# A change to a kernel

A Trainium2 kernel in raw Bass for eight cores. Each change is traced through the code before it is run; then its result is given, and at the end why.

## The inputs

From the reference program:

~~~python
kernel_name = 'mk_adj_resnorm_d2_adj_r2_e01957'
_drawn_inputs = setup_inputs
def setup_inputs(seed: int=0):
    np.random.seed(seed)
    _w = jnp.asarray
    def _rec_inputs():
        import jax
        import jax.numpy as jnp
        _gk = jax.random.key(seed)
        x = -0.0002928 + 1 * jax.random.normal(jax.random.fold_in(_gk, 1), (2048, 512), jnp.float32)
        _a = jax.random.bernoulli(jax.random.fold_in(_gk, 2), 0.000976562, (2048, 2048))
        _a = jnp.logical_or(_a, jnp.swapaxes(_a, -1, -2))
        _a = jnp.logical_or(_a, jnp.eye(2048, dtype=bool))
        _af = _a.astype(jnp.float32)
        adj = _af
        return (x, adj)
    x, adj = _rec_inputs()
    def _L0_gnn_setup():
        import jax, jax.numpy as jnp
        import numpy as np
        N = 2048
        D_IN = 512
        H = 16
        DH = D_IN // H
        ALPHA = 0.2
        MASK_VAL = -65500.0
        key = jax.random.key(seed)
        ks = jax.random.split(key, 7)
        x = jax.random.normal(ks[0], (N, D_IN), dtype=jnp.float32)
        adj = jax.random.randint(ks[1], (N, N), 0, 2).astype(jnp.float32)
        s = 1.0 / np.sqrt(D_IN)
        W_seq = jax.random.normal(ks[2], (D_IN, D_IN), dtype=jnp.float32) * s
        a1 = jax.random.normal(ks[3], (DH,), dtype=jnp.float32) / np.sqrt(DH)
        a2 = jax.random.normal(ks[4], (DH,), dtype=jnp.float32) / np.sqrt(DH)
        W_out = jax.random.normal(ks[5], (D_IN, D_IN), dtype=jnp.float32) * s
        b_out = jax.random.normal(ks[6], (D_IN,), dtype=jnp.float32) * 0.01
        return {'x': x, 'adj': adj, 'W_seq': W_seq, 'a1': a1, 'a2': a2, 'W_out': W_out, 'b_out': b_out}
    _L0_gnn_all = _L0_gnn_setup()
    _L0_gnn_in = {k: v for k, v in _L0_gnn_all.items() if k in ('W_seq', 'a1', 'a2', 'W_out', 'b_out')}
    del _L0_gnn_all
    def _L1_gnn_setup():
        import jax, jax.numpy as jnp
        import numpy as np
        N = 4096
        IN_FEATURES = 512
        OUT_FEATURES = 512
        key = jax.random.key(seed)
        k_x, k_adj, k_w, k_b = jax.random.split(key, 4)
        x = jax.random.normal(k_x, (N, IN_FEATURES), dtype=jnp.float32)
        adj = jax.random.uniform(k_adj, (N, N), dtype=jnp.float32)
        stdv = 1.0 / np.sqrt(OUT_FEATURES)
        weight = jax.random.uniform(k_w, (IN_FEATURES, OUT_FEATURES), dtype=jnp.float32, minval=-stdv, maxval=stdv)
        bias = jax.random.uniform(k_b, (OUT_FEATURES,), dtype=jnp.float32, minval=-stdv, maxval=stdv)
        return {'x': x, 'adj': adj, 'weight': weight, 'bias': bias}
    _L1_gnn_all = _L1_gnn_setup()
    _L1_gnn_in = {k: v for k, v in _L1_gnn_all.items() if k in ('weight', 'bias')}
    del _L1_gnn_all
    return {'x': x, 'adj': adj, 'L0_gnn_W_seq': _L0_gnn_in['W_seq'], 'L0_gnn_a1': _L0_gnn_in['a1'], 'L0_gnn_a2': _L0_gnn_in['a2'], 'L0_gnn_W_out': _L0_gnn_in['W_out'], 'L0_gnn_b_out': _L0_gnn_in['b_out'], 'L1_gnn_weight': _L1_gnn_in['weight'], 'L1_gnn_bias': _L1_gnn_in['bias']}
def setup_inputs(seed=0):
    import zlib
    import numpy as np
    out = dict(_drawn_inputs(seed))
    spreads = {}
    factors = {'L0_gnn_b_out': 3.896, 'L1_gnn_bias': 3.878}
    for name, (base, spread) in spreads.items():
        noise = np.random.default_rng([zlib.crc32(name.encode()), seed]).standard_normal(out[name].shape)
        drawn = base * np.exp(spread * noise) if base else spread * noise
        out[name] = jnp.asarray(drawn.astype(out[name].dtype))
    for name, factor in factors.items():
        out[name] = (out[name] * factor).astype(out[name].dtype)
    return out
~~~

## The kernel

This version passes the check below. Parts that the changes do not touch are left out, as marked.

~~~python
import numpy as np
import concourse.bass as bass
from concourse import mybir
from contextlib import ExitStack
P = 128
N = 2048
D = 512
H = 16
DH = D // H
T = N // P
KC = D // P
CORES = 8
OWN = N // CORES
OT = OWN // P
# ... lines 15 to 17 left out
RT = NR // P
# ... lines 19 to 28 left out
LONG = RT
SETS = RT + 1
BUFFERS = 4
ROW = N + K
ORDER = [0, 1, LONG] + list(range(2, RT))
FIRST_MIXED = 3
SUMS = 3
# ... lines 36 to 48 left out
HALVED = (0, 1, 2)
ROWS = 5
LONG_ROW = RT % ROWS
CB = BLOCK * P
# ... lines 53 to 62 left out
STEEP = 2.0 ** 40
UP = 64.0
# ... lines 65 to 70 left out
PARTS = ((0, 0), (0, 1), (1, 0))
fp32, fp16 = mybir.dt.float32, mybir.dt.float16
# ... lines 73 to 76 left out
def spread(ap, shape):
    return ap.to_broadcast(shape)
# ... lines 79 to 81 left out
    def sb(self, name, shape, dt):
        return self.ctx.enter_context(self.nc.sbuf_tensor(name, shape, dt))
    def pb(self, name, shape, dt):
        return self.ctx.enter_context(self.nc.psum_tensor(name, shape, dt))
    def sem(self, name):
        if (self.stage, name) not in self.sems:
            taken = self.again.pop() if self.again else self.nc.alloc_semaphore(f"{self.stage}_{name}")
            self.sems[self.stage, name] = taken
        return self.sems[self.stage, name]
# ... lines 91 to 97 left out
        self.idb = r.sb("idb", [P, P], fp16)
        self.w16 = [[r.sb(f"w_{m}{w}", [P, KC, D], fp16) for w in ("h", "l")] for m in ("out", "gcn")]
        self.bias = r.sb("bias", [P, 2, D], fp32)
        self.x1 = r.sb("x1_own", [P, OT, D], fp32)
# ... lines 102 to 116 left out
        self.before = r.sb("before", [P, P], fp16)
# ... lines 118 to 128 left out
        self.xr = self.aux[:, :, 0:D]
# ... lines 130 to 133 left out
        self.aux_listed_in = r.sem("aux_listed_in")
# ... lines 135 to 150 left out
def prepare(nc, kept, lists, io):
    with ExitStack() as ctx:
        r = Room(nc, ctx, "prepare", io)
        sb, pb, sem = r.sb, r.pb, r.sem
        sc = kept.sc
        xs, rows, idx = lists.xs, lists.rows, lists.idx
        xp = [sb(f"x{w}", [P, KC, 2, CB], fp16) for w in ("h", "l")]
# ... lines 158 to 188 left out
        before = lists.before
# ... lines 190 to 253 left out
        x_split = sem("x_split")
# ... lines 255 to 292 left out
        def _(sp):
# ... lines 294 to 323 left out
        def _(pool):
# ... lines 325 to 403 left out
        def _(act):
# ... lines 405 to 425 left out
            def count(t):
# ... lines 427 to 483 left out
        def _(dve):
            def x_low(b, parts=(0, 1)):
                halves = np.split(np.arange(CB), 2 if b in HALVED else 1)
# ... lines 487 to 598 left out
            nc.vector.scalar_tensor_tensor(wp16[1][:, :, D:WX], wa[:], UP, wp16[0][:, :, D:WX], ALU.mult,
                                           ALU.subtract).then_inc(wa_split, 1)
# ... lines 601 to 634 left out
            nc.vector.tensor_tensor(behind[:], lists.own_place[:], own_list[:, :, K], ALU.subtract).then_inc(list_step, 1)
# ... lines 636 to 638 left out
            nc.vector.tensor_tensor(chosen[:], spread(lists.one_to_eight[:][:, None, :], [P, 2 * CHUNKS[0], K]),
                                    spread(behind[:][:, :, None], [P, 2 * CHUNKS[0], K]), ALU.is_equal).then_inc(list_step, 1)
# ... lines 641 to 662 left out
        def _(pe):
            def x_tile(x, k, t):
                return xp[x][:, k, t // BLOCK % 2, t % BLOCK * P:(t % BLOCK + 1) * P]
            def project(t):
                b = t // BLOCK
                pe.wait_ge(x_split, splits(b) + 1 if b in HALVED and t % BLOCK < BLOCK // 2 else splits(b + 1))
# ... lines 669 to 763 left out
def attend_lists(nc, kept, lists, io):
    with ExitStack() as ctx:
        r = Room(nc, ctx, "lists", io)
        sb, pb, sem = r.sb, r.pb, r.sem
        nodes, idx = lists.nodes, lists.idx
        wh, wl = kept.w16[0]
# ... lines 770 to 779 left out
        top_s = sb("top_s", [P, SETS, H], fp32)
        scores16 = sb("scores16", [P, 2, SETS, 2, H], fp16)
# ... lines 782 to 786 left out
        rec = sb("rec", [P, 2, 2, H], fp32)
        ht = sb("ht", [P, 2, D], fp32)
        hp = sb("hp", [P, 2, 2, D], fp16)
        h_t = sb("h_t", [P, 2, 2, KC, P], fp16)
        y = sb("y", [P, 2, D], fp32)
# ... lines 792 to 797 stand in the diff
        rs = sb("rs", [P, 2, 1], fp32)
        shift = sb("shift", [P, 2, 1], fp32)
        consts = sb("consts", [P, 3], fp32)
        smax = sb("smax", [P, 2 * H], fp32)
        gmx = sb("gmx", [2 * H, 1], fp32)
        grow = sb("grow", [1, 2 * H], fp32)
        x1r = sb("x1r", [P, 2, D], fp32)
        xp = sb("xp", [P, 2, 2, D], fp16)
# ... lines 806 to 809 left out
        pacc = [pb(f"pacc{u}", [P, D], fp32) for u in range(SUMS)]
        scores_bank = pb("scores_bank", [P, BANK], fp32)
        ph = pb("ph", [P, 2, KC, P], fp16)
        pm = pb("pm", [P, D], fp32)
        pg = [pb(f"pg{u}", [P, 2, OWN], fp32) for u in range(2)]
        pden = pm[:, 0:RT * H].rearrange("p (t h) -> p t h", t=RT)
        longer_at = pm[:, RT * H:RT * H + 1]
        pmax = pm[:, RT * H + P:RT * H + 2 * P]
        expanded = scores_bank[:, 0:W * 2 * H].rearrange("p (c a h) -> p c a h", a=2, h=H)
        den = scores_bank[:, W * 2 * H:(W * 2 + SETS) * H].rearrange("p (s h) -> p s h", h=H)
        lists_out = pg[0][:].rearrange("p a n -> p (a n)")[:, 0:2 * W * COLUMNS].rearrange("p (c n) -> p c n", n=COLUMNS)
        long_sums = pacc[ORDER.index(LONG)][:, BANK // 2:BANK // 2 + 2]
        long_list = pacc[ORDER.index(LONG)][:, 0:CHUNKS[LONG] * COLUMNS].rearrange("p (c n) -> p c n", n=COLUMNS)
        turning = [ph[:].rearrange("p w k n -> p (w k) n"),
# ... lines 824 to 865 left out
        h_ready = sem("h_ready")
        h_high = sem("h_high")
        h_split = sem("h_split")
        h_turned = sem("h_turned")
        h_out = sem("h_out")
        mixed = sem("mixed")
        y_ready = sem("y_ready")
        y_neg = sem("y_neg")
        y_exp = sem("y_exp")
        y_elu = sem("y_elu")
        z_ready = sem("z_ready")
        stats_ready = sem("stats_ready")
        var_ready = sem("var_ready")
        consts_set = sem("consts_set")
# ... lines 880 to 885 stand in the diff
        sums_high = sem("sums_high")
        bias_loaded = sem("bias_loaded")
        sums_low = sem("sums_low")
        own_biased = sem("own_biased")
        own_mixed = sem("own_mixed")
# ... lines 891 to 897 left out
        SLOTS = range(SETS + 4)
# ... lines 899 to 901 left out
        own_out = pacc[0:OT]
        def edges_of(n):
            return CHUNKS[ORDER[n]]
# ... lines 905 to 910 left out
        def mixed_in(n):
            if n == FIRST_MIXED:
                return [t for t in range(RT) if ORDER.index(t) < n]
            return [t for t in range(RT) if ORDER.index(t) == n - 1 >= FIRST_MIXED]
        def mixed_later(n):
            return FIRST_MIXED <= n < HELPED[0]
        def bank(n):
# ... lines 918 to 923 stand in the diff
            sp.dma_start(lists.aux[:, 0:OT, :], io["aux"][0:OWN, :].rearrange("(t p) n -> p t n", p=P)
                         ).then_inc(lists.aux_own_in, 16)
            sp.dma_start(kept.bias[:].rearrange("p m n -> p (m n)"), io["biases"]).then_inc(bias_loaded, 16)
            for t in range(OT):
                sp.wait_ge(own_ready, t + 1)
                sp.dma_start(io["out"][t * P:(t + 1) * P, :], y_own[:, t]).then_inc(written, 16)
        @block.gpsimd
        def _(pool):
            def fetch(n):
                for k in range(edges_of(n)):
                    nc.gpsimd.indirect_dma_start(
                        nodes[:, n % BUFFERS, k, :], None, io["table"],
                        bass.IndirectOffsetOnAxis(ap=lists.edges[:, BASE[ORDER[n]] + k:BASE[ORDER[n]] + k + 1], axis=0)
# ... lines 937 to 942 left out
            def rstd(t):
                u = t % 2
                pool.wait_ge(var_ready, t + 1)
                if t >= 2:
                    pool.wait_ge(x1_ready, 2 * (t - 1))
                nc.gpsimd.tensor_tensor(ve[:, u], mv[:, u, 1:2], consts[:, 0:1], ALU.add).then_inc(rstd_step, 1)
                nc.gpsimd.tensor_tensor(neg[:, u], mv[:, u, 0:1], consts[:, 2:3], ALU.mult).then_inc(rstd_step, 1)
                pool.wait_ge(rstd_step, 3 * t + 1)
                nc.gpsimd.tensor_tensor(rs[:, u], ve[:, u], consts[:, 1:2], ALU.pow).then_inc(rstd_step, 1)
                pool.wait_ge(rstd_step, 3 * t + 3)
                nc.gpsimd.tensor_tensor(shift[:, u], neg[:, u], rs[:, u], ALU.mult).then_inc(rstd_ready, 1)
# ... lines 954 to 966 left out
            for n in range(SETS + RSTD_AT + 1):
                if n < SETS:
# ... lines 969 to 973 left out
                    elif ORDER[n] >= OT:
                        pool.wait_ge(listed_chunks, (1, 3, 4)[(ORDER[n] - OT) // 2])
                    fetch(n)
                for t in mixed_in(n - RSTD_AT):
# ... lines 978 to 980 left out
                if n == SETS + 2:
                    pool.wait_ge(x_split, OT)
                    for t in range(OT):
                        nc.gpsimd.tensor_tensor(kept.x1[:, t], kept.x1[:, t], kept.bias[:, 1, :], ALU.add).then_inc(own_biased, 1)
# ... lines 985 to 990 left out
        def _(act):
            def edge_exp(n):
# ... lines 993 to 995 left out
                nc.scalar.activation(el[:, n % 2, 0:edges_of(n)], es[:, n % 2, 0:edges_of(n)], ACT.Exp).then_inc(e_exp, 1)
            def keep_rows(s):
                j, c = TURNS.index(s), CHUNKS[s]
                act.wait_ge(rows_turned, j + 1)
                nc.scalar.activation(edge_rows[:, BASE[s]:BASE[s] + c, :], turning[j % 2][:, 0:c, :], ACT.Copy).then_inc(rows_ready, 1)
            def x1_high(t):
                u = t % 2
# ... lines 1003 to 1031 stand in the diff
            keep_rows(3)
            edge_exp(0)
            keep_rows(LONG)
            for n in SLOTS:
                if n - 1 == ORDER.index(LONG):
                    act.wait_ge(set_summed, n)
                    nc.scalar.activation(part[:, 0], bank(n - 1)[:], ACT.Copy).then_inc(part_high, 1)
                if mixed_later(n - 1):
                    for t in mixed_in(n - 1)[:-1]:
                        elu_exp(t)
                    for t in mixed_in(n):
                        high(t)
                    edge_exp(n + 1)
                    for t in mixed_in(n - 2):
                        x1_high(t)
# ... lines 1047 to 1052 stand in the diff
                    for t in mixed_in(n - 1):
                        elu_exp(t)
                for t in mixed_in(n):
                    high(t)
                if n < SETS:
                    for t in mixed_in(n - 1):
                        elu_exp(t)
                for t in early[:1]:
                    turned(t)
                if n + 1 < SETS:
# ... lines 1063 to 1068 left out
                if n == 1:
                    act.wait_ge(lists.aux_own_in, 16)
                    act.wait_ge(lists.aux_listed_in, 16 * (RT - OT))
                    act.wait_ge(long_masked, 1)
                    nc.scalar.activation(lists.from_own, lists.al, ACT.Copy).then_inc(al_high, 1)
                for t in mixed_in(n - 2):
                    x1_high(t)
                for t in late:
                    turned(t)
            for u in range(2):
# ... lines 1079 to 1082 left out
                nc.scalar.activation(kept.g16[0][:, 2 * u:2 * u + 2], pg[u][:], ACT.Copy).then_inc(sums_high, 1)
        @block.vector
        def _(dve):
            def guards(first, end):
# ... lines 1087 to 1092 left out
                nc.vector.tensor_tensor(top_s[:, first:end], lists.row_scores[:, first:end, 0],
                                        spread(kept.G[:, None, H:2 * H], shape), ALU.add).then_inc(guard_step, 1)
# ... lines 1095 to 1100 left out
                nc.vector.tensor_tensor(kept16[1], at, kept16[0], ALU.subtract).then_inc(guard_step, 1)
# ... lines 1102 to 1109 left out
            def list_chunks(j, first, count, found):
                at = 5 * j
                dve.wait_ge(list_out, j + 1)
                nc.vector.tensor_tensor(behind[:, 0:count], lists.place[:, 0:count], found[:, 0:count, K],
                                        ALU.subtract).then_inc(list_step, 1)
# ... lines 1115 to 1118 left out
                nc.vector.tensor_tensor(chosen[:, 0:count], spread(lists.one_to_eight[:][:, None, :], [P, count, K]),
                                        spread(behind[:, 0:count][:, :, None], [P, count, K]), ALU.is_equal).then_inc(list_step, 1)
                dve.wait_ge(list_step, at + 3)
                nc.vector.tensor_tensor(chosen[:, 0:count], chosen[:, 0:count], found[:, 0:count, 0:K], ALU.mult).then_inc(list_step, 1)
                dve.wait_ge(list_step, at + 4)
                nc.vector.tensor_reduce(column[:, 0:count], chosen[:, 0:count], AX.X, ALU.add).then_inc(list_step, 1)
# ... lines 1125 to 1143 left out
            def edge_low(n):
                u, c = n % 2, edges_of(n)
                dve.wait_ge(e_leaky, n + 1)
                nc.vector.tensor_tensor(es[:, u, 0:c], es[:, u, 0:c], expanded[:, 0:c, 1], ALU.subtract).then_inc(e_low, 1)
            def weigh(n, k):
# ... lines 1149 to 1151 left out
                nc.vector.tensor_tensor(at, at, spread(el[:, n % 2, k, :][:, :, None], [P, H, DH]),
                                        ALU.mult).then_inc(weighed, 1)
            def den_sum(t):
                if t == 0:
                    dve.wait_ge(den_summed, 1)
                    nc.vector.tensor_tensor(long_den[:], pden, spread(lists.unlisted[:][:, :, None], [P, RT, H]),
                                            ALU.add).then_inc(den_out, 1)
                    dve.wait_ge(den_out, 1)
                dve.wait_ge(den_ready, ORDER.index(t) + 1)
                nc.vector.scalar_tensor_tensor(rec[:, t % 2, 0], den[:, t], TINY, long_den[:, t], ALU.max, ALU.add).then_inc(den_added, 1)
            def den_rec(t):
                dve.wait_ge(den_added, t + 1)
                nc.vector.reciprocal(rec[:, t % 2, 1], rec[:, t % 2, 0]).then_inc(rec_made, 1)
            def normalise(t):
# ... lines 1166 to 1186 stand in the diff
                if t < OT:
                    dve.wait_ge(lists.aux_own_in, 16)
                else:
                    dve.wait_ge(lists.aux_listed_in, 16 * (RT - OT))
                if t >= 2:
                    dve.wait_ge(x1_ready, 2 * (t - 1))
                nc.vector.scalar_tensor_tensor(z[:, u], ye[:, u], -1.0, lists.xr[:, t, :], ALU.add,
                                               ALU.add).then_inc(z_ready, 1)
            def stats(t):
                dve.wait_ge(z_ready, t + 1)
                nc.vector.bn_stats(st[:, t % 2], z[:, t % 2]).then_inc(stats_ready, 1)
            def variance(t):
                dve.wait_ge(stats_ready, t + 1)
                nc.vector.bn_aggr(mv[:, t % 2], st[:, t % 2]).then_inc(var_ready, 1)
            def x_last(t):
# ... lines 1202 to 1211 stand in the diff
                                               ALU.is_gt, ALU.mult).then_inc(long_masked, 1)
                dve.wait_ge(long_masked, 1)
                nc.vector.max_index(found2[:], lists.eight_ones[:], lists.rest_ended).then_inc(long_searched, 1)
                dve.wait_ge(long_searched, 1)
                nc.vector.tensor_scalar(valid[:], found2[:, 0:LONG_K], float(N), None, ALU.is_lt).then_inc(long_step, 1)
# ... lines 1217 to 1246 left out
            def part_low(n):
# ... lines 1248 to 1250 left out
                nc.vector.tensor_tensor(den16[:, 1], den[:, LONG], den16[:, 0], ALU.subtract).then_inc(part_split, 1)
                dve.wait_ge(part_high, 1)
                nc.vector.tensor_tensor(part[:, 1], bank(n)[:], part[:, 0], ALU.subtract).then_inc(part_split, 1)
# ... lines 1254 to 1256 left out
            def do(step, tiles):
                for t in tiles:
                    step(t)
# ... lines 1260 to 1272 left out
            for n in SLOTS:
                after, now, norm = mixed_in(n - 1), mixed_in(n), mixed_in(n - 2)
                if n < FIRST_MIXED:
                    if n == 1:
                        guards(OT, SETS)
                    for k in range(edges_of(n)):
                        weigh(n, k)
                    if n < 2:
                        for t in range(*BATCHES[n + 1]):
                            spread_rows(t)
# ... lines 1283 to 1288 stand in the diff
                    do(den_sum, now)
                    do(den_rec, now)
                    do(normalise, now)
                    do(elu, after)
                    do(h_low, now)
                    do(add_x, after)
                    do(stats, after)
                    do(variance, after)
                    do(x_last, norm)
                    do(x_low, norm)
                    continue
                if mixed_later(n - 1):
                    weigh_some(n, 0)
                    do(biased, after[:-1])
# ... lines 1303 to 1311 left out
                    do(elu, after[:-1])
                    do(h_low, now)
                    edge_low(n + 1)
                    do(biased, after[-1:])
# ... lines 1316 to 1352 left out
            for u in range(2):
                dve.wait_ge(sums_high, u + 1)
                nc.vector.tensor_tensor(kept.g16[1][:, 2 * u:2 * u + 2], pg[u][:], kept.g16[0][:, 2 * u:2 * u + 2],
                                        ALU.subtract).then_inc(sums_low, 1)
            dve.wait_ge(own_biased, OT)
            for t in range(OT):
# ... lines 1359 to 1362 left out
                nc.vector.bn_stats(st_own[:, t], z_own[:, t]).then_inc(own_stats, 1)
                dve.wait_ge(own_stats, t + 1)
                nc.vector.bn_aggr(mv_own[:, t], st_own[:, t]).then_inc(own_var, 1)
# ... lines 1366 to 1370 left out
        def _(pe):
            def sum_edges(n, ks):
                last = None
                for k in ks:
# ... lines 1375 to 1377 left out
                    else:
                        pe.wait_ge(last_weighed, HELP * HELPED.index(n) + k - by_dve(n) + 1)
                    if k == 0:
                        pe.wait_ge(rows_ready, TURNS.index(s) + 1)
                        if n >= SUMS:
                            if ORDER[n - SUMS] == LONG:
                                pe.wait_ge(part_split, 3)
                            else:
                                pe.wait_ge(h_ready, ORDER[n - SUMS] + 1)
# ... lines 1387 to 1399 left out
            def list_rows(first, end, out):
                pe.wait_ge(spread_made, TURNS.index(end - 1) - OT + 1)
# ... lines 1402 to 1412 left out
            def expand(n):
                s = ORDER[n]
# ... lines 1415 to 1418 left out
                if n > FIRST_MIXED:
                    pe.wait_ge(den_added, len([t for m in range(n) for t in mixed_in(m)]))
# ... lines 1421 to 1428 left out
            def sum_weights(n):
                s = ORDER[n]
                if n + 1 < SETS:
                    pe.wait_ge(e_low, n + 2)
                else:
                    pe.wait_ge(den_added, len([t for m in range(n + 1) for t in mixed_in(m)]))
                for k in range(CHUNKS[s]):
                    last = nc.tensor.matmul(den[:, s], edge_rows[:, BASE[s] + k, :], el[:, n % 2, k, :], start=(k == 0),
                                            stop=(k == CHUNKS[s] - 1))
                last.then_inc(den_ready, 1)
            def add_long(t):
                for w in range(2):
                    last = nc.tensor.matmul(bank(ORDER.index(t))[:], lists.long_row[:, t, :], part[:, w], start=False,
# ... lines 1442 to 1456 stand in the diff
                    pe.wait_ge(y_ready, t)
                for k in range(KC):
                    for m, (x, w) in enumerate(PARTS):
                        last = nc.tensor.matmul(pm[:], h_t[:, t % 2, x, k, :], (wh, wl)[w][:, k, :],
# ... lines 1461 to 1471 stand in the diff
                                                stop=(t == RT - 1 and w == 1), skip_group_check=True)
                    if t == RT - 1 and k == 1:
                        last.then_inc(first_sums, 1)
                last.then_inc(gathered, 1)
# ... lines 1476 to 1491 left out
            list_rows(LONG, SETS, long_list)
            turn_rows(LONG)
            for n in SLOTS:
                now = mixed_in(n)
                ks = range(edges_of(n)) if n < SETS else []
                begun = (1 if mixed_later(n - 1) else min(2, len(ks) - 1)) if ks else 0
                held = max(begun, len(ks) - 3) if ks else 0
                if n - 1 == ORDER.index(LONG):
# ... lines 1500 to 1509 left out
                sum_edges(n, ks[0:begun])
                if n + 1 < SETS:
                    expand(n + 1)
                if mixed_later(n - 1):
                    mix(mixed_in(n - 1)[-1])
                sum_edges(n, ks[begun:held])
                if n < SETS:
                    for t in mixed_in(n - 3):
# ... lines 1518 to 1520 left out
                if n >= SETS:
                    for t in mixed_in(n - 3):
                        gather(t)
                if n in HELPED:
                    sum_edges(n, ks[held:-1])
                    for t in now:
                        mix(t)
                    sum_edges(n, ks[-1:]).then_inc(set_summed, 1)
                    sum_weights(n)
                    add_long(ORDER[n])
                    continue
                if ks:
                    sum_edges(n, ks[held:]).then_inc(set_summed, 1)
                    if n < 2:
                        list_batch(n + 1)
                    sum_weights(n)
                    if n > ORDER.index(LONG):
# ... lines 1538 to 1544 stand in the diff
            def own_high(t, u):
                pe.wait_ge(sums_high, u + 1)
                for k in range(2 * u, 2 * u + 2):
                    for w in range(2):
                        nc.tensor.matmul(own_out[t][:], kept.g16[0][:, k, t * P:(t + 1) * P], kept.w16[1][w][:, k, :],
# ... lines 1550 to 1557 left out
            pe.wait_ge(h_ready, RT - 1)
# ... lines 1559 to 1575 left out
def clear(nc, sems):
    with nc.Block() as block:
        @block.sync
        def _(sp):
            for s in sems:
                sp.sem_clear(s)
def dense_values(nc, kept, ways, io):
    with ExitStack() as ctx:
        r = Room(nc, ctx, "dense_values", io)
        sb, pb, sem = r.sb, r.pb, r.sem
        V, S2, sc = ways.V, ways.S2, kept.sc
        xs = V[:].rearrange("p t h c -> p (t h c)")[:, 0:2 * KC * N].bitcast(fp32).rearrange("p (k n) -> p k n", k=KC)
        xp = [sb(f"dx{w}", [P, KC, N], fp16) for w in ("h", "l")]
# ... lines 1589 to 1604 left out
        x_split = sem("x_split")
# ... lines 1606 to 1613 left out
        def _(sp):
# ... lines 1615 to 1621 left out
        def _(act):
            act.wait_ge(exp_in, 1)
            nc.scalar.activation(F[:, 0], tt[:], ACT.Exp).then_inc(exp_out, 1)
            nc.scalar.activation(F[:, 1], tt[:], ACT.Exp, scale=SLOPE).then_inc(exp_out, 1)
            act.wait_ge(w_loaded, 16)
            nc.scalar.activation(wp16[0][:], wf[:], ACT.Copy, scale=UP).then_inc(w_high, 1)
            for k in range(KC):
                act.wait_ge(x_loaded[k], 16)
                nc.scalar.activation(xp[0][:, k], xs[:, k], ACT.Copy).then_inc(x_high, 1)
            for t in range(T):
                act.wait_ge(scaled, 2 * t + 2)
                nc.scalar.activation(V[:, t, :, 0:CV], vt[:, t % 2].rearrange("p h a c -> p h (a c)"),
                                     ACT.Copy).then_inc(v_high, 1)
        @block.vector
        def _(dve):
# ... lines 1637 to 1639 left out
            nc.vector.tensor_tensor(tt[:], sc[:, :, 1, :], spread(kept.G[:, None, H:2 * H], [P, T, H]),
                                    ALU.subtract).then_inc(exp_in, 1)
# ... lines 1642 to 1644 left out
            nc.vector.scalar_tensor_tensor(wp16[1][:], wf[:], UP, wp16[0][:], ALU.mult, ALU.subtract).then_inc(w_split, 1)
            for k in range(KC):
                dve.wait_ge(x_high, k + 1)
                nc.vector.tensor_tensor(xp[1][:, k], xs[:, k], xp[0][:, k], ALU.subtract).then_inc(x_split, 1)
            dve.wait_ge(exp_out, 2)
            for t in range(T + 1):
                u = t % 2
                if t < T:
# ... lines 1653 to 1655 left out
                    nc.vector.tensor_tensor(vt[:, u, :, :, 0:DH],
                                            spread(psq[u][:].rearrange("p (h d) -> p h d", h=H)[:, :, None, :],
                                                   [P, H, 2, DH]),
                                            spread(F[:, :, t, :].rearrange("p a h -> p h a")[:, :, :, None],
                                                   [P, H, 2, DH]), ALU.mult).then_inc(scaled, 1)
                    nc.vector.tensor_scalar(vt[:, u, :, :, DH], F[:, :, t, :].rearrange("p a h -> p h a"), UP, None,
                                            ALU.mult).then_inc(scaled, 1)
                if t:
                    dve.wait_ge(v_high, t)
                    nc.vector.tensor_tensor(V[:, t - 1, :, CV:CW], vt[:, 1 - u].rearrange("p h a c -> p h (a c)"),
                                            V[:, t - 1, :, 0:CV], ALU.subtract).then_inc(v_split, 1)
        @block.tensor
        def _(pe):
# ... lines 1669 to 1673 left out
            pe.wait_ge(x_split, KC)
# ... lines 1675 to 1682 left out
def dense_rows(nc, kept, ways, io, half):
    with ExitStack() as ctx:
        r = Room(nc, ctx, "dense_rows", io)
        sb, pb, sem = r.sb, r.pb, r.sem
# ... lines 1687 to 1704 left out
        def _(sp):
# ... lines 1706 to 1717 left out
        def _(pool):
# ... lines 1719 to 1726 left out
        def _(act):
            act.wait_ge(row_step, 4)
            nc.scalar.activation(ea[:], ea[:], ACT.Exp).then_inc(row_exp, 1)
            for t in range(RT):
                for f in range(2):
                    act.wait_ge(edges_turned, 2 * t + f + 1)
                    nc.scalar.activation(adjT[:, t, f * (T // 2):(f + 1) * (T // 2), :], pat[f][:], ACT.Copy,
                                         scale=float(FP8_ONE)).then_inc(edges_out, 1)
        @block.vector
        def _(dve):
            nc.vector.tensor_tensor(t1[:], kept.sc[:, half * RT:(half + 1) * RT, 0, :],
                                    spread(kept.G[:, None, H:2 * H], [P, RT, H]), ALU.add).then_inc(row_step, 1)
# ... lines 1739 to 1741 left out
            nc.vector.tensor_tensor(ea[:, :, 0], t1[:], lr[:], ALU.subtract).then_inc(row_step, 1)
            nc.vector.scalar_tensor_tensor(ea[:, :, 1], t1[:], SLOPE, lr[:], ALU.mult, ALU.subtract).then_inc(row_step, 1)
# ... lines 1744 to 1747 left out
        def _(pe):
# ... lines 1749 to 1757 left out
def dense_way(nc, kept, io):
    sems, halves = io["sems"], ("dense_rows", "dense_attend", "dense_finish")
# ... lines 1760 to 1771 left out
def dense_attend(nc, ways, io, half):
    with ExitStack() as ctx:
        r = Room(nc, ctx, "dense_attend", io)
        sb, pb, sem = r.sb, r.pb, r.sem
# ... lines 1776 to 1810 left out
        def _(sp):
# ... lines 1812 to 1816 left out
        def _(act):
# ... lines 1818 to 1826 left out
            for h in range(H):
# ... lines 1828 to 1831 left out
                for c in range(NCH):
                    for j in range(CH * c + CH // 2, CH * (c + 1)):
                        ins = nc.scalar.activation(edge[a][:, j, :].bitcast(fp8), s1b[a][:], ACT.Sigmoid,
                                                   bias=S2[:, h, 1, j:j + 1], scale=STEEP, saturate=False)
# ... lines 1836 to 1840 left out
        def _(dve):
# ... lines 1842 to 1879 left out
        def _(pe):
# ... lines 1881 to 1889 left out
            for h in range(H):
# ... lines 1891 to 1895 left out
                for c in range(NCH):
                    pe.wait_ge(masked, NCH * h + c + 1)
                    for j in range(CH * c, CH * (c + 1)):
                        for i in range(RT):
                            b, o = i // TB, (i % TB) * CW
                            ins = nc.tensor.matmul(pe_e[a][:, b, o:o + CW],
                                                   edge[a][:, j, i * P:(i + 1) * P].bitcast(fp8), V[:, j, h, :],
                                                   start=(j == 0 and i % TB == 0), stop=(j == T - 1),
                                                   skip_group_check=True)
                ins.then_inc(head_done, 1)
        @block.gpsimd
        def _(pool):
# ... lines 1908 to 1924 left out
def dense_finish(nc, kept, ways, io, half):
    with ExitStack() as ctx:
        r = Room(nc, ctx, "dense_finish", io)
        sb, pb, sem = r.sb, r.pb, r.sem
        hid, al, idb = ways.hid, ways.al, kept.idb
        wh, wl = kept.w16[0]
        tag = f"_{half}"
        xr = sb(f"xr{tag}", [P, RT, D], fp32)
        rec = sb(f"rec{tag}", [P, RT, H], fp32)
        ht = sb(f"ht{tag}", [P, 2, D], fp32)
        hp = sb(f"hp{tag}", [P, 2, 2, D], fp16)
        h_t = sb(f"h_t{tag}", [P, 2, 2, KC, P], fp16)
        y = sb(f"y{tag}", [P, 2, D], fp32)
        ye = sb(f"ye{tag}", [P, 2, D], fp32)
        z = sb(f"z{tag}", [P, 2, D], fp32)
        st = sb(f"st{tag}", [P, 2, 6], fp32)
        mv = sb(f"mv{tag}", [P, 2, 2], fp32)
        ve = sb(f"ve{tag}", [P, 2, 1], fp32)
        rs = sb(f"rs{tag}", [P, 2, 1], fp32)
        consts = sb(f"consts{tag}", [P, 2], fp32)
        x1r = sb(f"x1r{tag}", [P, 2, D], fp32)
        xp = sb(f"xp{tag}", [P, 2, 2, D], fp16)
        ph = [pb(f"ph{u}{tag}", [P, 2, KC, P], fp16) for u in range(2)]
        pm = [pb(f"pm{u}{tag}", [P, D], fp32) for u in range(2)]
# ... lines 1949 to 1957 left out
        def x1(t):
            return kept.x1[:, t, :] if t < first else x1r[:, t % 2, :]
        block = ctx.enter_context(nc.Block())
        @block.sync
        def _(sp):
# ... lines 1963 to 1965 left out
        def _(pool):
# ... lines 1967 to 1989 left out
        def _(act):
# ... lines 1991 to 2027 left out
        def _(dve):
# ... lines 2029 to 2031 left out
            def biased(t):
# ... lines 2033 to 2048 left out
            def norm(t):
# ... lines 2050 to 2053 left out
            def x_low(t):
# ... lines 2055 to 2074 left out
        def _(pe):
# ... lines 2076 to 2083 left out
            def mix(t):
                pe.wait_ge(h_out, t + 1)
                if t >= 2:
                    pe.wait_ge(y_ready, t - 1)
                for k in range(KC):
                    for m, (x, w) in enumerate(PARTS):
                        last = nc.tensor.matmul(pm[t % 2][:], h_t[:, t % 2, x, k, :], (wh, wl)[w][:, k, :],
                                                start=(k == 0 and m == 0), stop=(k == KC - 1 and m == 2))
                last.then_inc(mixed, 1)
# ... lines 2093 to 2105 left out
def write_own(nc, kept, io):
    with ExitStack() as ctx:
        r = Room(nc, ctx, "write", io)
        sb, pb, sem = r.sb, r.pb, r.sem
        wh, wl = kept.w16[1]
# ... lines 2111 to 2114 left out
        mv = sb("mv_own", [P, OT, 2], fp32)
        ve = sb("ve_own", [P, OT, 1], fp32)
        rs = sb("rs_own", [P, OT, 1], fp32)
# ... lines 2118 to 2125 left out
        def _(sp):
# ... lines 2127 to 2131 left out
        def _(pool):
# ... lines 2133 to 2143 left out
        def _(dve):
# ... lines 2145 to 2157 left out
        def _(pe):
# ... lines 2159 to 2164 left out
def result_landed(nc, io):
    with nc.Block() as block:
        @block.sync
        def _(sp):
# ... lines 2169 to 2179 left out
        kept = Kept(nc, ctx, io)
# ... lines 2181 to 2211 left out
~~~

## The check

Each version is built for the chip and then run in the instruction-level simulator with its race detector on. The run must end, and the outputs must be finite and agree with the reference within bounds. A version can fail by a data race, a semaphore race, a deadlock, NaN or inf, wrong values, a read of memory that it has not written, or a refusal by the build. The simulator fills memory that was never written with NaN and refuses most reads of bytes that still belong to an earlier tile. The race detector takes semaphore waits and drains, with what follows from them, as order. Queue order serves between TensorE's matmuls and transposes, except in the row-tile case below; on another engine it does not order a compute instruction's write after an earlier compute instruction's read, whatever the distance. It also counts as data races, when nothing orders them, two engines on one PSUM bank and 32-partition quadrant, reads included; two matmuls from different row tiles of one tiling mode into one bank and quadrant; and two Pool instructions in which different Q7 cores both read or both write the same 16 partitions, the cores being counted from each operand's start partition. A wait on an engine's compute instruction covers its earlier compute instructions. Most reads of SBUF or PSUM bytes last written under another tensor's name are refused, padding included.

## Change 1, to the kernel above

~~~diff
--- before.py
+++ after.py
@@ -792,6 +792,7 @@
         ye = sb("ye", [P, 2, D], fp32)
         z = sb("z", [P, 2, D], fp32)
         st = sb("st", [P, 2, 6], fp32)
+        last_st = sb("last_st", [P, 2, 6], fp32)
         mv = sb("mv", [P, 2, 2], fp32)
         ve = sb("ve", [P, 2, 1], fp32)
         neg = sb("neg", [P, 2, 1], fp32)
@@ -880,6 +881,7 @@
         rstd_step = sem("rstd_step")
         rstd_ready = sem("rstd_ready")
         x1_ready = sem("x1_ready")
+        last_x1 = sem("last_x1")
         x_split = sem("x_split")
         gathered = sem("gathered")
         first_sums = sem("first_sums")
@@ -918,6 +920,17 @@
             return pacc[n % SUMS]
         def x1(t):
             return kept.x1[:, t, :] if t < OT else x1r[:, t % 2, :]
+        def turn_bank(ks):
+            if ks.start == 0:
+                return ph[:, :, ks]
+            return pacc[0][:].bitcast(fp16)[:, 0:D].rearrange("p (w k n) -> p w k n", w=2, n=P)
+        def mix_bank(d):
+            return pm[:, d] if d.start == 0 else pacc[1][:, d]
+        def halves(t):
+            if t < RT - 1:
+                return [(t + 1, slice(0, D), slice(0, H), slice(0, KC))]
+            return [(RT + p, slice(p * D // 2, (p + 1) * D // 2), slice(p * H // 2, (p + 1) * H // 2),
+                     slice(p * KC // 2, (p + 1) * KC // 2)) for p in range(2)]
         block = ctx.enter_context(nc.Block())
         @block.sync
         def _(sp):
@@ -1003,29 +1016,33 @@
                 act.wait_ge(rstd_ready, t + 1)
                 if t >= 2:
                     act.wait_ge(gathered, t - 1)
-                nc.scalar.activation(xp[:, u, 0], z[:, u], ACT.Identity, bias=shift[:, u], scale=rs[:, u]).then_inc(x1_ready, 1)
+                for _, d, _, _ in halves(t):
+                    nc.scalar.activation(xp[:, u, 0, d], z[:, u, d], ACT.Identity, bias=shift[:, u], scale=rs[:, u]).then_inc(x1_ready, 1)
                 if t < RT - 1:
                     nc.scalar.activation(x1(t), z[:, u], ACT.Identity, bias=shift[:, u], scale=rs[:, u]).then_inc(x1_ready, 1)
             def high(t):
                 u = t % 2
-                act.wait_ge(h_ready, t + 1)
                 if t >= 2:
                     act.wait_ge(h_turned, t - 1)
-                nc.scalar.activation(hp[:, u, 0], ht[:, u], ACT.Copy).then_inc(h_high, 1)
+                for count, d, _, _ in halves(t):
+                    act.wait_ge(h_ready, count)
+                    nc.scalar.activation(hp[:, u, 0, d], ht[:, u, d], ACT.Copy).then_inc(h_high, 1)
             def elu_exp(t):
                 u = t % 2
-                act.wait_ge(y_ready, t + 1)
                 if t >= 2:
                     act.wait_ge(z_ready, t - 1)
-                nc.scalar.activation(ye[:, u], y[:, u], ACT.Relu, scale=-1.0).then_inc(y_neg, 1)
-                act.wait_ge(y_neg, t + 1)
-                nc.scalar.activation(ye[:, u], ye[:, u], ACT.Exp, scale=-1.0).then_inc(y_exp, 1)
+                for count, d, _, _ in halves(t):
+                    act.wait_ge(y_ready, count)
+                    nc.scalar.activation(ye[:, u, d], y[:, u, d], ACT.Relu, scale=-1.0).then_inc(y_neg, 1)
+                    act.wait_ge(y_neg, count)
+                    nc.scalar.activation(ye[:, u, d], ye[:, u, d], ACT.Exp, scale=-1.0).then_inc(y_exp, 1)
             def turned(t):
-                act.wait_ge(h_turned, t + 1)
                 if t >= 2:
                     act.wait_ge(mixed, t - 1)
-                nc.scalar.activation(h_t[:, t % 2].rearrange("p w k n -> p (w k n)"),
-                                     ph[:].rearrange("p w k n -> p (w k n)"), ACT.Copy).then_inc(h_out, 1)
+                for count, _, _, ks in halves(t):
+                    act.wait_ge(h_turned, count)
+                    nc.scalar.activation(h_t[:, t % 2, :, ks].rearrange("p w k n -> p w (k n)"),
+                                         turn_bank(ks).rearrange("p w k n -> p w (k n)"), ACT.Copy).then_inc(h_out, 1)
             keep_rows(0)
             keep_rows(1)
             keep_rows(2)
@@ -1047,6 +1064,12 @@
                     elu_exp(mixed_in(n - 1)[-1])
                     for t in mixed_in(n):
                         turned(t)
+                    continue
+                if n > SETS:
+                    for t in mixed_in(n - 2):
+                        x1_high(t)
+                    for t in mixed_in(n - 1):
+                        elu_exp(t)
                     continue
                 early, late = ([], mixed_in(n)) if LATE_WEIGHTS < n < HELPED[0] else (mixed_in(n), [])
                 if n >= SETS:
@@ -1166,21 +1189,40 @@
                 u = t % 2
                 dve.wait_ge(rec_made, t + 1)
                 dve.wait_ge(summed, t + 1)
-                nc.vector.tensor_tensor(ht[:, u].rearrange("p (h d) -> p h d", h=H),
-                                        bank(ORDER.index(t))[:].rearrange("p (h d) -> p h d", h=H),
-                                        spread(rec[:, u, 1, :][:, :, None], [P, H, DH]), ALU.mult).then_inc(h_ready, 1)
+                for _, d, hs, _ in halves(t):
+                    heads = hs.stop - hs.start
+                    nc.vector.tensor_tensor(ht[:, u, d].rearrange("p (h d) -> p h d", h=heads),
+                                            bank(ORDER.index(t))[:, d].rearrange("p (h d) -> p h d", h=heads),
+                                            spread(rec[:, u, 1, hs][:, :, None], [P, heads, DH]), ALU.mult).then_inc(h_ready, 1)
             def h_low(t):
-                dve.wait_ge(h_high, t + 1)
-                nc.vector.tensor_tensor(hp[:, t % 2, 1], ht[:, t % 2], hp[:, t % 2, 0], ALU.subtract).then_inc(h_split, 1)
+                for count, d, _, _ in halves(t):
+                    dve.wait_ge(h_high, count)
+                    nc.vector.tensor_tensor(hp[:, t % 2, 1, d], ht[:, t % 2, d], hp[:, t % 2, 0, d],
+                                            ALU.subtract).then_inc(h_split, 1)
             def biased(t):
-                dve.wait_ge(mixed, t + 1)
                 dve.wait_ge(bias_loaded, 16)
-                nc.vector.scalar_tensor_tensor(y[:, t % 2], pm[:], 1.0 / UP, kept.bias[:, 0, :], ALU.mult,
-                                               ALU.add).then_inc(y_ready, 1)
+                for count, d, _, _ in halves(t):
+                    dve.wait_ge(mixed, count)
+                    nc.vector.scalar_tensor_tensor(y[:, t % 2, d], mix_bank(d), 1.0 / UP, kept.bias[:, 0, d], ALU.mult,
+                                                   ALU.add).then_inc(y_ready, 1)
             def elu(t):
                 u = t % 2
                 dve.wait_ge(y_exp, t + 1)
                 nc.vector.scalar_tensor_tensor(ye[:, u], y[:, u], 0.0, ye[:, u], ALU.max, ALU.add).then_inc(y_elu, 1)
+            def finish_last(t):
+                u = t % 2
+                dve.wait_ge(lists.aux_listed_in, 16 * (RT - OT))
+                dve.wait_ge(x1_ready, 2 * (t - 1))
+                for p, (count, d, _, _) in enumerate(halves(t)):
+                    dve.wait_ge(y_exp, count)
+                    nc.vector.scalar_tensor_tensor(ye[:, u, d], y[:, u, d], 0.0, ye[:, u, d], ALU.max, ALU.add).then_inc(y_elu, 1)
+                    dve.wait_ge(y_elu, count)
+                    nc.vector.scalar_tensor_tensor(z[:, u, d], ye[:, u, d], -1.0, lists.xr[:, t, d], ALU.add,
+                                                   ALU.add).then_inc(z_ready, 1)
+                    dve.wait_ge(z_ready, count)
+                    nc.vector.bn_stats(last_st[:, p], z[:, u, d]).then_inc(stats_ready, 1)
+                dve.wait_ge(stats_ready, RT + 1)
+                nc.vector.bn_aggr(mv[:, u], last_st[:].rearrange("p a s -> p (a s)")).then_inc(var_ready, 1)
             def add_x(t):
                 u = t % 2
                 dve.wait_ge(y_elu, t + 1)
@@ -1202,10 +1244,13 @@
                 if t == RT - 1:
                     dve.wait_ge(rstd_ready, t + 1)
                     nc.vector.tensor_scalar(x1(t), z[:, t % 2], mv[:, t % 2, 0:1], rs[:, t % 2], ALU.subtract,
-                                            ALU.mult).then_inc(x1_ready, 1)
+                                            ALU.mult).then_inc(last_x1, 1)
             def x_low(t):
-                dve.wait_ge(x1_ready, 2 * t + 2)
-                nc.vector.tensor_tensor(xp[:, t % 2, 1], x1(t), xp[:, t % 2, 0], ALU.subtract).then_inc(x_split, 1)
+                if t == RT - 1:
+                    dve.wait_ge(last_x1, 1)
+                for p, (_, d, _, _) in enumerate(halves(t)):
+                    dve.wait_ge(x1_ready, 2 * t + 1 + p if t == RT - 1 else 2 * t + 2)
+                    nc.vector.tensor_tensor(xp[:, t % 2, 1, d], x1(t)[:, d], xp[:, t % 2, 0, d], ALU.subtract).then_inc(x_split, 1)
             def find_long():
                 dve.wait_ge(lists.long_edges_in, 16)
                 nc.vector.scalar_tensor_tensor(lists.rest, lists.node, lists.long_last[:], lists.rows[LONG_ROW],
@@ -1283,6 +1328,12 @@
                     weights_of(n + 1)
                     if n < 2:
                         list_batch(n + 1)
+                    continue
+                if n > SETS:
+                    do(x_last, norm)
+                    do(x_low, norm)
+                    do(biased, after)
+                    do(finish_last, after)
                     continue
                 if n >= SETS:
                     do(biased, after)
@@ -1442,15 +1493,28 @@
                                             stop=(w == 1))
                 last.then_inc(summed, 1)
             def h_turn(t):
-                pe.wait_ge(h_split, t + 1)
                 if t >= 1:
                     pe.wait_ge(h_out, t)
                 else:
                     pe.wait_ge(rows_ready, len(TURNS))
-                for w in range(2):
-                    for k in range(KC):
-                        last = nc.tensor.transpose(ph[:, w, k, :], hp[:, t % 2, w, k * P:(k + 1) * P], kept.idb[:])
-                last.then_inc(h_turned, 1)
+                for count, _, _, ks in halves(t):
+                    pe.wait_ge(h_split, count)
+                    for w in range(2):
+                        for k in range(ks.start, ks.stop):
+                            last = nc.tensor.transpose(turn_bank(ks)[:, w, k - ks.start, :],
+                                                       hp[:, t % 2, w, k * P:(k + 1) * P], kept.idb[:])
+                    last.then_inc(h_turned, 1)
+            def mix_last(t):
+                pe.wait_ge(y_ready, t)
+                for count, _, _, ks in halves(t):
+                    pe.wait_ge(h_out, count)
+                    for _, d, _, _ in halves(t):
+                        for k in range(ks.start, ks.stop):
+                            for m, (x, w) in enumerate(PARTS):
+                                last = nc.tensor.matmul(mix_bank(d), h_t[:, t % 2, x, k, :], (wh, wl)[w][:, k, d],
+                                                        start=(k == 0 and m == 0), stop=(k == KC - 1 and m == 2))
+                        if ks.start:
+                            last.then_inc(mixed, 1)
             def mix(t):
                 pe.wait_ge(h_out, t + 1)
                 if t >= 1:
@@ -1461,11 +1525,14 @@
                                                 start=(k == 0 and m == 0), stop=(k == KC - 1 and m == 2))
                 last.then_inc(mixed, 1)
             def gather(t):
-                pe.wait_ge(x_split, t + 1)
                 pe.wait_ge(al_high, 1)
                 pe.wait_ge(listed_chunks, 4)
                 pe.wait_ge(rows_ready, len(TURNS))
                 for k in range(KC):
+                    if k == 0:
+                        pe.wait_ge(x_split, t + 1)
+                    elif k == KC // 2 and t == RT - 1:
+                        pe.wait_ge(x_split, RT + 1)
                     for w in range(2):
                         last = nc.tensor.matmul(pg[k // 2][:, k % 2], xp[:, t % 2, w, k * P:(k + 1) * P],
                                                 lists.from_own[:, t, :], start=(t == 0 and w == 0 and k % 2 == 0),
@@ -1538,7 +1605,10 @@
                         add_long(ORDER[n])
                 if not mixed_later(n):
                     for t in now:
-                        mix(t)
+                        if t == RT - 1:
+                            mix_last(t)
+                        else:
+                            mix(t)
                 for t in now[1:]:
                     mix(t - 1)
                     h_turn(t)
~~~

### Trace

1. Hunks in order.
- `last_st` [P,2,6] fp32 is a new SBUF tensor (48 bytes of data per partition).
- `last_x1` is a new semaphore.
- Helpers: `turn_bank` (ph or pacc[0] as fp16), `mix_bank` (pm or pacc[1]), `halves(t)` (one entry, or two for t = RT-1).
- Act: `x1_high`, `high`, `elu_exp`, `turned` loop over `halves`; a new branch `if n > SETS`.
- Vector: `normalise`, `h_low`, `biased` loop over halves; new `finish_last`; `x_last` increments `last_x1`; `x_low` runs in halves; a new branch `if n > SETS`.
- Tensor: `h_turn` in halves, new `mix_last`, `gather` waits on x_split per k, `mix_last` called for t = RT-1.

2. Numbers. The line defining NR is left out. The tuple `(1, 3, 4)[(ORDER[n] - OT) // 2]` with OT = 2 and RT even suits RT = 8, which is used below. Then ORDER = [0,1,8,2,3,4,5,6,7] and SETS = 9. Tile 5 uses pacc[0] (n=6), tile 6 uses pacc[1] (n=7), tile 7 uses pacc[2] (n=8). `mixed_in(9)` = [7], `mixed_in(8)` = [6], `mixed_in(10)` = []. `halves(7)` gives (8, 0:256, heads 0:8, ks 0:2) and (9, 256:512, heads 8:16, ks 2:4); `halves(3)` gives (4, all).

3. Do the counts agree? Tiles 0 to 6 leave h_ready, h_high, h_split, h_turned, h_out, mixed, y_ready, y_neg, y_exp, y_elu, z_ready, stats_ready and x_split at 7 each. Tile 7 adds two to each, giving 8 and 9, exactly the `count` values. In `mix_last`, `if ks.start: last.then_inc(mixed, 1)` fires only for ks 2:4, once per d: 8 then 9. `stats_ready` reaches 9 = RT + 1, the value waited for. var_ready still gets one increment, so Pool's `var_ready, t + 1` = 8 holds.

4. x1_ready: tiles 0 to 6 give 14. Tile 7 now gives 15 and 16, both from Act, while Vector's increment moved to last_x1. `x_low(7)` waits for `2 * t + 1 + p` = 15, 16. Could two producers meet one wait? No: x1_ready now has only Act as producer, and last_x1 only Vector. Pool's `x1_ready, 2 * (t - 1)` is at most 12 there. The total stays at 16.

5. turn_bank. `pacc[0][:].bitcast(fp16)[:, 0:D]` is 512 fp16 = 2·2·128, so the rearrange fits, within a 2 KiB bank. The transpose output is fp16 like hp, and every run is 128 even elements on a 4-byte boundary, the shape in which the Trainium skill's PSUM page says each element lands at its own address. Both writes and the Act read go through the name pacc0.

6. Who else has pacc[0] then? Its last occupant is tile 5, read by `normalise(5)` on Vector. PE writes it after `pe.wait_ge(h_split, 9)`, and that Vector instruction comes later than normalise(5), so the wait covers it. Act reads ph after h_turned 8 while PE writes pacc[0]: two banks, no collision. Before the first half, `pe.wait_ge(h_out, t)` = 7 frees ph from turned(6).

7. mix_bank. PE waits `y_ready, 7`, so biased(6) has finished with pm. pacc[1] was read by normalise(6), which precedes the h_split that led to h_out 8. The loop runs k=0,1 into pm[:,0:256], k=0,1 into pacc[1][:,256:512], then k=2,3 for each. Would one `start` clear the other group's bits? The zero region is one bank and these are two banks, so no. Both groups start at k=0,m=0 and stop at k=3,m=2. Vector reads pm at mixed 8 while PE writes pacc[1]; pacc[1] is read only at 9.

8. own_out is pacc[0:2], so its later matmuls must follow those reads. The code after the slots has `pe.wait_ge(h_ready, RT - 1)`; lines 1559 to 1575 are left out. They come after the slot loop, whose n=12 trip runs gather(7) on the same queue. gather(7) waits x_split 8 and 9, behind biased(7)'s pacc[1] reads. Act's pacc[0] read is covered by h_out 9 in `mix_last`. The old wait therefore suffices.

9. Vector and Act trips for n > SETS, checked for a deadlock. At n=10, Act: x1_high(6), then elu_exp(7). Vector: x_low(6) waits x1_ready 14 (from x1_high(6)), then biased(7), then finish_last(7), which needs y_exp 8, 9. x1_high(6) needs rstd_ready 7 (variance(6) ran in slot 9) and gathered 5 (gather(4) in PE slot 9, needing x_low(4) from slot 8). Nothing there needs tile 7's work of slot 10. At n=11, Act: x1_high(7) needs rstd_ready 8, from finish_last's bn_aggr, and gathered 6, from gather(5) in PE slot 10. Vector: x_last(7), x_low(7). `after` is empty at 11 and 12. Nothing that the skipped bodies did is lost, since mixed_in(10) and later are empty.

10. finish_last in detail. First half: y_exp 8, elu to ye[:,1,0:256], y_elu 8, z half, z_ready 8, bn_stats into last_st[:,0]; then the second with 9. Each same-engine read has its wait: y_elu, z_ready, stats_ready. Act's second half touches ye and y at 256:512 only, disjoint from Vector's ye 0:256. z[:,1] of tile 5 was read by Act's x1_high(5); x1_ready 12 covers that. mv[:,1] of tile 5 was read by Pool before rstd_ready 6, which x1_high(5) waited for.

11. bn_aggr gets [P,12], two six-value records of equal length; both are written before stats_ready 9. Does that give mean and variance of all 512? Each record covers 256 values, so the aggregate over both is the full-row statistic, provided that bn_aggr merges records. The Trainium skill does not describe that instruction's operand; taking several records is what an aggregating form is for.

12. Buffer reuse with the parity slot. y[:,1] is written by biased(7) after mixed 8; PE had waited y_ready 7 from biased(6) in slot 9, after elu(5) in slot 8, so Vector's earlier read is ordered. Act's relu(5) precedes y_exp 6, which elu(5) waited for. x1r[:,1] is written by x_last(7) after rstd_ready 8, which follows var_ready 8 and hence x_low(5). xp[:,1,1] is written after x1_ready 15, behind `gathered, t - 1` = 6, so gather(5) is done. h_t[:,1] is written after mixed 6.

13. gather(7): k=0 waits 8, k=2 waits 9; k=0,1 read xp columns 0:256, both words written by x_split 8 (the high word through x1_ready 15). first_sums at k=1 therefore precedes only pg[1]'s matmuls, a different bank from the pg[0] Act reads.

14. x_low(7) reads x1r after `last_x1, 1`. The rearranges `"p w k n -> p w (k n)"` have matching [P,2,256] shapes for halves. The inner `for _, d, _, _` in mix_last does not overwrite count or ks. The added space is small.

15. No fault found. The riskiest new access is the reuse of pacc[0] and pacc[1] for tile 7, closed by `pe.wait_ge(h_split, count)` and by gather's x_split waits before own_out. Some doubt remains over left-out lines and bn_aggr's operand form. The forecast is that the version passes.

Verdict before the run: it passes the check (chance of passing: 87 in 100).

### Result

The version passed the check. It also gave the right result on a Trainium2 chip.

## Why change 1 passed

A near version failed with a data race:

~~~text
PsumBankConflict: PSUM bank conflict (core 0): Activation READ(ph) and the earlier PE WRITE(ph) both use PSUM bank 4, partitions 0-31, and nothing orders them: the earlier instruction is PE instruction #1026 and engine Activation is only synchronized with PE instructions through #1022.
Prior Instruction I-2657 :  PE Matmult out=[dt.float16@ph_set+896:[[1024, 128], [1, 128]]] in=[dt.float16@idb_set:[[128, 128], [1, 128]], dt.float16@hp_set+1920:[[2048, 128], [1, 128]]] start_tensor_calc=True stop_tensor_calc=True is_transpose=True tile_size=(128, 128) tile_position=(0, 0)  update:S[lists_h_turned]++1
[cut]
~~~

From that version to this one (the hunks that bear on the fault; one other is left out):

~~~diff
--- before.py
+++ after.py
@@ -921,4 +921,10 @@
         def x1(t):
             return kept.x1[:, t, :] if t < OT else x1r[:, t % 2, :]
+        def turn_bank(ks):
+            if ks.start == 0:
+                return ph[:, :, ks]
+            return pacc[0][:].bitcast(fp16)[:, 0:D].rearrange("p (w k n) -> p w k n", w=2, n=P)
+        def mix_bank(d):
+            return pm[:, d] if d.start == 0 else pacc[1][:, d]
         def halves(t):
             if t < RT - 1:
@@ -1037,5 +1043,5 @@
                     act.wait_ge(h_turned, count)
                     nc.scalar.activation(h_t[:, t % 2, :, ks].rearrange("p w k n -> p w (k n)"),
-                                         ph[:, :, ks].rearrange("p w k n -> p w (k n)"), ACT.Copy).then_inc(h_out, 1)
+                                         turn_bank(ks).rearrange("p w k n -> p w (k n)"), ACT.Copy).then_inc(h_out, 1)
             keep_rows(0)
             keep_rows(1)
@@ -1496,20 +1502,18 @@
                     for w in range(2):
                         for k in range(ks.start, ks.stop):
-                            last = nc.tensor.transpose(ph[:, w, k, :], hp[:, t % 2, w, k * P:(k + 1) * P], kept.idb[:])
+                            last = nc.tensor.transpose(turn_bank(ks)[:, w, k - ks.start, :],
+                                                       hp[:, t % 2, w, k * P:(k + 1) * P], kept.idb[:])
                     last.then_inc(h_turned, 1)
             def mix_last(t):
                 pe.wait_ge(y_ready, t)
-                pe.wait_ge(h_out, RT)
-                for k in range(0, KC // 2):
-                    for m, (x, w) in enumerate(PARTS):
-                        nc.tensor.matmul(pm[:], h_t[:, t % 2, x, k, :], (wh, wl)[w][:, k, :], start=(k == 0 and m == 0),
-                                         stop=False, skip_group_check=True)
-                pe.wait_ge(h_out, RT + 1)
-                for _, d, _, _ in halves(t):
-                    for k in range(KC // 2, KC):
-                        for m, (x, w) in enumerate(PARTS):
-                            last = nc.tensor.matmul(pm[:, d], h_t[:, t % 2, x, k, :], (wh, wl)[w][:, k, d], start=False,
-                                                    stop=(k == KC - 1 and m == 2), skip_group_check=True)
-                    last.then_inc(mixed, 1)
+                for count, _, _, ks in halves(t):
+                    pe.wait_ge(h_out, count)
+                    for _, d, _, _ in halves(t):
+                        for k in range(ks.start, ks.stop):
+                            for m, (x, w) in enumerate(PARTS):
+                                last = nc.tensor.matmul(mix_bank(d), h_t[:, t % 2, x, k, :], (wh, wl)[w][:, k, d],
+                                                        start=(k == 0 and m == 0), stop=(k == KC - 1 and m == 2))
+                        if ks.start:
+                            last.then_inc(mixed, 1)
             def mix(t):
                 pe.wait_ge(h_out, t + 1)
~~~

The easiest place to break is the last tile's turn. Act starts copying the first half at the first `h_turned` increment, while PE, waiting only for Vector's `h_split`, goes on to transpose the second half.

In the near version both halves lay in `ph`. `ph_set+896` is w=1, k=3, and `hp_set+1920` is slot 1, w=1, k=3: the last transpose of the second half. Act was ordered only through #1022, four instructions before #1026, which fits the end of the first half's four transposes. The second half's four follow with nothing between them and Act's read.

The deciding rule, in the message and on the Trainium skill's PSUM page, is that two engines on one bank and quadrant need an order, even at disjoint columns.

Here `turn_bank` returns `pacc[0][:].bitcast(fp16)...` for the second half, so Act's `ph` read and PE's writes fall in different banks. `pacc[0]` is free by then: `pe.wait_ge(h_split, count)` at 9 follows `normalise(5)`, its last Vector reader.

`mix_bank` does the same for `pm`. The near version's `mix_last` wrote the second half of `pm` after the first `mixed` increment. Likely the next conflict, against Vector's read; not run, since the message stops at `ph`.

The trace in hindsight. The forecast was right. Step 6 decided it ("two banks, no collision", with `pacc[0]` freed through h_split 9), and step 7 did the same for `pm` and `pacc[1]`. 

Recounted: tile 7 raises the halved counters from 7 to 8 and 9, x1_ready ends at 16, and gather(7) falls in n=12.

Step 2 took RT = 8 from an index tuple, as NR is left out; slot 1 in the near message agrees that RT-1 is odd. Step 11 guessed that bn_aggr merges two records; the passing check and the right result on the chip settle that. Steps 8 and 12 partly rested on left-out lines: the own matmuls after the loop, and slot 8's Vector body.

To carry over. When a PSUM result is split so that another engine reads the first part while TensorE still writes the second, check that the parts lie in different banks, not merely different columns. For each borrowed bank, find the wait that follows its last reader.
